# A change to a kernel

A Trainium2 kernel in Tile for eight cores. Each change is traced through the code before it is run; then its result is given, and at the end why.

## The inputs

From the reference program:

~~~python
kernel_name = 'mk_seq_preln_d1_jaxref_r4_1837bf'
_drawn_inputs = setup_float32
def setup_float32(seed: int=0):
    np.random.seed(seed)
    _w = jnp.asarray
    def _L0_attn_setup():
        import jax, jax.numpy as jnp
        import numpy as np
        MAX_WAVELENGTH = 10000.0
        NEG_INF = -1000000000.0
        def apply_rope(x):
            S, D = (x.shape[1], x.shape[-1])
            inv_freq = 1.0 / MAX_WAVELENGTH ** (jnp.arange(0, D, 2, dtype=jnp.float32) / D)
            t = jnp.arange(S, dtype=jnp.float32)[:, None] * inv_freq[None, :]
            emb = jnp.concatenate([t, t], axis=-1)
            cos = jnp.cos(emb)[None, :, None, :].astype(x.dtype)
            sin = jnp.sin(emb)[None, :, None, :].astype(x.dtype)
            x1, x2 = jnp.split(x, 2, axis=-1)
            rotated = jnp.concatenate([-x2, x1], axis=-1)
            return x * cos + rotated * sin
        key = jax.random.key(0)
        k1, k2, k3 = jax.random.split(key, 3)
        B, S, dim = (2, 512, 256)
        x = jax.random.normal(k1, (B, S, dim), dtype=jnp.float32)
        w_qkv = jax.random.normal(k2, (dim, 3 * dim), dtype=jnp.float32) * dim ** (-0.5)
        w_proj = jax.random.normal(k3, (dim, dim), dtype=jnp.float32) * dim ** (-0.5)
        b_proj = jnp.zeros((dim,), dtype=jnp.float32)
        return {'x': x, 'w_qkv': w_qkv, 'w_proj': w_proj, 'b_proj': b_proj}
    _L0_attn_in = _L0_attn_setup()
    def _L0_ffn_setup():
        import jax, jax.numpy as jnp
        import numpy as np
        INPUT_SIZE = 256
        OUTPUT_SIZE = 256
        key = jax.random.key(0)
        kx, kt, kp, ktn, kpn = jax.random.split(key, 5)
        x = jax.random.normal(kx, (8, 512, INPUT_SIZE), dtype=jnp.float32)
        theta = jax.random.normal(kt, (INPUT_SIZE, OUTPUT_SIZE), dtype=jnp.float32) * 0.02
        phi = jax.random.normal(kp, (INPUT_SIZE, OUTPUT_SIZE), dtype=jnp.float32) * 0.02
        theta_noise = jax.random.normal(ktn, (INPUT_SIZE, OUTPUT_SIZE), dtype=jnp.float32) * 0.01
        phi_noise = jax.random.normal(kpn, (INPUT_SIZE, OUTPUT_SIZE), dtype=jnp.float32) * 0.01
        return {'x': x, 'theta': theta, 'phi': phi, 'theta_noise': theta_noise, 'phi_noise': phi_noise}
    _L0_ffn_in = _L0_ffn_setup()
    _d = {'L0_attn_x': _L0_attn_in['x'], 'L0_attn_w_qkv': _L0_attn_in['w_qkv'], 'L0_attn_w_proj': _L0_attn_in['w_proj'], 'L0_attn_b_proj': _L0_attn_in['b_proj'], 'L0_ffn_theta': _L0_ffn_in['theta'], 'L0_ffn_phi': _L0_ffn_in['phi'], 'L0_ffn_theta_noise': _L0_ffn_in['theta_noise'], 'L0_ffn_phi_noise': _L0_ffn_in['phi_noise']}
    _x0 = _d['L0_attn_x']
    _d['L0_attn_x'] = jax.random.normal(jax.random.fold_in(jax.random.key(0), 1), (4, 2048, 256), dtype=_x0.dtype)
    del _x0
    return _d
def setup_float32(seed=0):
    import zlib
    import numpy as np
    out = dict(_drawn_inputs(seed))
    spreads = {'L0_attn_b_proj': (0.0, 0.1)}
    factors = {'L0_ffn_theta': 8.0, 'L0_ffn_theta_noise': 8.0}
    for name, (base, spread) in spreads.items():
        noise = np.random.default_rng([zlib.crc32(name.encode()), seed]).standard_normal(out[name].shape)
        drawn = base * np.exp(spread * noise) if base else spread * noise
        out[name] = jnp.asarray(drawn.astype(out[name].dtype))
    for name, factor in factors.items():
        out[name] = (out[name] * factor).astype(out[name].dtype)
    return out
def setup_inputs():
    return {k: jnp.asarray(v).astype(jnp.bfloat16) for k, v in setup_float32(0).items()}
~~~

## The kernel

This version passes the check below. Parts that the changes do not touch are left out, as marked.

~~~python
from contextlib import ExitStack
import numpy as np
import concourse.bass as bass
from concourse import mybir
from concourse.replica_groups import get_cc_xor_peer_info
FP32 = mybir.dt.float32
BF16 = mybir.dt.bfloat16
I32 = mybir.dt.int32
ACT = mybir.ActivationFunctionType
ALU = mybir.AluOpType
ENG = mybir.EngineType
S = 2048
D = 256
H = 16
HD = 16
NCH = 4
TWO_PI = 6.283185307179586
SUM_LO = 1e-20
SUM_HI = 1e20
def input_shard_spec():
    return {"L0_attn_x": (("core_a", "core_b"), None, None)}
def _tables():
# ... lines 23 to 26 left out
    ext = np.tile(np.concatenate([np.cos(ang), np.sin(ang)], 0), (4, 1)).astype(bf)
    own = np.stack([ext[:, p::2] for p in range(2)])
    k = np.arange(128)[:, None]
    j = np.arange(64)[None, :]
    mask = np.stack([2 * j + p >= k for p in range(2)]).astype(bf)
    qpos = 2 * np.arange(256).reshape(2, 128).T[:, :, None]
    mask2 = np.stack([np.arange(512)[None, None, :] <= qpos + p for p in range(2)]).astype(bf)
# ... lines 34 to 38 left out
    early = np.concatenate([np.eye(128), ssum, sel], 1).astype(bf)
    return ext, own, mask, mask2, early
def kernel(tc, ins, outs):
    nc = tc.nc
# ... lines 43 to 52 left out
    early_d = nc.inline_tensor(early_np, name="early_tab")
    with (
        tc.sbuf_pool(name="const", bufs=1) as cst,
        tc.sbuf_pool(name="work", bufs=2) as wk,
        tc.sbuf_pool(name="pt", bufs=8) as ptp,
        tc.psum_pool(name="spool", bufs=3) as sps,
        tc.psum_pool(name="accp", bufs=1) as accps,
        tc.psum_pool(name="bgp", bufs=1) as bgps,
        ExitStack() as stack,
    ):
        stack.enter_context(tc.manual_schedule(engines={ENG.Activation, ENG.PE, ENG.DVE, ENG.Pool}))
        xs = [cst.tile([128, 4, D], BF16, name=f"xs{c}") for c in range(NCH)]
        rope = [cst.tile([128, 512], BF16, name=f"rope{c}") for c in range(NCH)]
        ropeq = [cst.tile([128, 256], BF16, name=f"ropeq{c}") for c in range(NCH)]
        early_sb = cst.tile([128, 260], BF16, name="early_sb")
        ident, ssum, sel = early_sb[:, 0:128], early_sb[:, 128:256], early_sb[:, 256:260]
        mask = cst.tile([128, 64], BF16, name="mask")
        mask2 = cst.tile([128, 2, 512], BF16, name="mask2")
        w_sb = cst.tile([128, 2, 3 * D], BF16, name="w_sb")
        wp_sb = cst.tile([128, 4, D], BF16, name="wp_sb")
        b_sb = cst.tile([1, D], BF16, name="b_sb")
        bb_sb = cst.tile([128, D], BF16, name="bb_sb")
        onec = cst.tile([128, 1], BF16, name="onec")
        nc.vector.memset(onec[:], 1.0)
        ones = cst.tile([1, 128], BF16, name="ones")
        nc.vector.memset(ones[:], 1.0)
        th = cst.tile([128, 4, 2, D], BF16, name="th")
        xown = cst.tile([128, 8, D], BF16, name="xown")
        zero = cst.tile([128, 512], BF16, name="zero")
        nc.vector.memset(zero[:], 0.0)
        mhalf = cst.tile([128, 4], FP32, name="mhalf")
# ... lines 84 to 86 left out
        def load_x(c, n=1):
            w = 4 // n
            for i in range(n):
                nc.sync.dma_start(
                    out=xs[c][:, i * w : i * w + w, :], in_=xv[:, 4 * c + i * w : 4 * c + i * w + w, :]
                )
        def load_rope(c):
            nc.sync.dma_start(out=rope[c][:], in_=rope_d[:, c * 512 : c * 512 + 512])
            nc.sync.dma_start(
                out=ropeq[c][:],
                in_=own_d[bass.ds(par, 1), :, c * 256 : c * 256 + 256].rearrange("q p n -> (q p) n"),
            )
        def load_x0(eng, i):
            eng.dma_start(out=xs[0][:, 2 * i : 2 * i + 2, :], in_=xv[:, 2 * i : 2 * i + 2, :])
# ... lines 101 to 105 left out
        for i, nm in enumerate(["L0_ffn_theta", "L0_ffn_theta_noise", "L0_ffn_phi", "L0_ffn_phi_noise"]):
            eng = nc.sync if i < 2 else nc.scalar
            eng.dma_start(out=th[:, i, :, :], in_=ins[nm].rearrange("(k p) n -> p k n", p=128))
        nc.scalar.dma_start(out=w_sb[:, :, 512:768], in_=wv3[:, :, 512:768])
        nc.scalar.preload_act_table_set("trig_and_small")
        par = nc.sync.partition_id() % 2
        parpe = nc.tensor.partition_id() % 2
        load_rope(0)
        nc.sync.dma_start(out=mask[:], in_=mask_d[bass.ds(par, 1), :, :].rearrange("q p n -> (q p) n"))
        for c in range(1, NCH):
            load_x(c)
            load_rope(c)
        nc.sync.dma_start(out=xown[:], in_=xo[bass.ds(par, 1), :, :, :].rearrange("q r t d -> (q r) t d"))
        nc.sync.dma_start(out=mask2[:], in_=mask2_d[bass.ds(par, 1), :, :, :].rearrange("q p t n -> (q p) t n"))
        warm = sps.tile([128, 2, 512], FP32, name="s")
        for i in range(8):
            nc.tensor.matmul(warm[:, i % 2, :], lhsT=zero[:, 0:128], rhs=zero[:], start=True, stop=True)
        wext = cst.tile([128, 2, 32, 32], BF16, name="wext")
        def expand_w():
            for kt in range(2):
                wv = w_sb[:, kt, 0:512].rearrange("p (h d) -> p h d", d=16)
                nc.vector.tensor_copy(wext[:, kt, :, 0:16], wv)
                nc.vector.tensor_copy(wext[:, kt, :, 24:32], wv[:, :, 0:8])
                nc.vector.tensor_scalar(wext[:, kt, :, 16:24], wv[:, :, 8:16], -1.0, None, ALU.mult)
        def wx(kind, kt, g):
            return wext[:, kt, 16 * kind + 4 * g : 16 * kind + 4 * g + 4, :].rearrange("p h d -> p (h d)")
        cs = cst.tile([128, 2, 2, D], BF16, name="cs")
        tf = [wk.tile([128, 512], FP32, name=f"tf{k}", bufs=1) for k in range(2)]
        tn = [wk.tile([128, 512], I32, name=f"tn{k}", bufs=1) for k in range(2)]
        half = wk.tile([128, 512], FP32, name="half", bufs=1)
        ang = {}
        def angle_sum():
            ang["ps"] = ps = sps.tile([128, 2, 512], FP32, name="s")
            for k in range(2):
                for j in range(2):
                    nc.tensor.matmul(
                        ps[:, k, :],
                        lhsT=ident,
                        rhs=th[:, 2 * k + j, :, :].rearrange("p a n -> p (a n)"),
                        start=j == 0,
                        stop=j == 1,
                    )
        def angle_round(k):
            nc.scalar.activation(tn[k][:], ang["ps"][:, k, :], ACT.Copy, scale=1.0 / TWO_PI)
        def angle_wrap(k):
            nc.vector.scalar_tensor_tensor(tf[k][:], tn[k][:], -TWO_PI, ang["ps"][:, k, :], ALU.mult, ALU.add)
        def angle_sin(k):
            if k == 0:
                nc.scalar.activation(half[:], tf[0][:], ACT.Sin, scale=0.5)
            else:
                nc.scalar.activation(cs[:, :, 1, :], tf[1][:].rearrange("p (a n) -> p a n", a=2), ACT.Sin)
        def angle_cos():
            h2 = half[:].rearrange("p (a n) -> p a n", a=2)
            nc.vector.scalar_tensor_tensor(cs[:, :, 0, :], h2, 2.0, h2, ALU.mult, ALU.mult)
        def load_late_weights():
            nc.gpsimd.memset(wp_sb[:], 0.0)
            for h in range(4):
                nc.gpsimd.dma_start(
                    out=wp_sb[32 * h : 32 * h + 16, :, :],
                    in_=wproj.rearrange("(g h d) n -> h d g n", g=4, h=4)[h],
                )
            nc.gpsimd.dma_start(out=b_sb[:], in_=bproj.rearrange("(o n) -> o n", o=1))
            nc.gpsimd.dma_start(out=bb_sb[:], in_=bproj.rearrange("(o n) -> o n", o=1).broadcast_to([128, D]))
        xnT = [cst.tile([128, 2, 512], BF16, name=f"xnT{c}") for c in range(NCH)]
        kx = [cst.tile([128, 4, 512], BF16, name=f"kx{c}") for c in range(NCH)]
        qx = [cst.tile([128, 4, 256], BF16, name=f"qx{c}") for c in range(NCH)]
        vx = [cst.tile([128, 4, H, 32], BF16, name=f"vx{c}") for c in range(NCH)]
        rbuf = cst.tile([128, 4, 8, 2, D], BF16, name="rbuf")
        def ln_stats(src, n, tag):
            st = wk.tile([128, n, 6], FP32, name=f"st{tag}")
            mv = wk.tile([128, n, 2], FP32, name=f"mv{tag}")
            for i in range(n):
                nc.vector.bn_stats(st[:, i, :], src(i))
            for i in range(n):
                nc.vector.bn_aggr(mv[:, i, :], st[:, i, :])
            rs = wk.tile([128, n], FP32, name=f"rs{tag}")
            nc.gpsimd.tensor_scalar(rs[:], mv[:, :, 1], 1e-5, None, ALU.add)
            nc.gpsimd.tensor_tensor(rs[:], rs[:], mhalf[:, 0:n], ALU.pow)
            return mv, rs
        def sbank(dt=FP32):
            return sps.tile([128, 2, 512] if dt == FP32 else [128, 2, 1024], dt, name="s")
        turn = [0]
        def bank(early, dt=FP32):
            turn[0] += 1
            if early and turn[0] % 2:
                return sbank(dt)[:, 0, :]
            return bgps.tile([128, 512] if dt == FP32 else [128, 1024], dt, name="bg")[:]
        def prep_tasks(c, early):
            xn = wk.tile([128, 4, D], BF16, name="xn")
            qe = wk.tile([128, 4, 256], BF16, name="qe")
            sv = {}
            def stats():
                sv["s"] = ln_stats(lambda i: xs[c][:, i, :], 4, "a")
            def apply():
                mv, rs = sv["s"]
                for i in range(4):
                    eng = nc.vector if c == 0 or (c == 1 and i < 2) else nc.gpsimd
                    eng.tensor_scalar(
                        xn[:, i, :], xs[c][:, i, :], mv[:, i, 0:1], rs[:, i : i + 1], ALU.subtract, ALU.mult
                    )
            def vinit():
                nc.gpsimd.memset(vx[c][:, :, :, 17:32], 0.0)
                nc.gpsimd.memset(vx[c][:, :, :, 16:17], 1.0)
            def tr():
                tp = bank(early, BF16).rearrange("p (a t n) -> p a t n", a=2, t=4)
                for dt in range(2):
                    for t in range(4):
                        nc.tensor.transpose(tp[:, dt, t, :], xn[:, t, dt * 128 : dt * 128 + 128], ident)
                flat = xnT[c][:].rearrange("p a n -> p (a n)")
                src = tp.rearrange("p a t n -> p (a t n)")
                (nc.scalar.copy if c == 1 else nc.vector.tensor_copy)(flat, src)
            def k_mm(g, dst=None):
                sv["k"] = kp = bank(early) if dst is None else dst
                for dt in range(2):
                    nc.tensor.matmul(kp, lhsT=wx(1, dt, g), rhs=xnT[c][:, dt, :], start=dt == 0, stop=dt == 1)
            def k_mul(g):
                nc.vector.tensor_mul(kx[c][:, g, :], sv["k"], rope[c][:])
            def k(g):
                k_mm(g)
                k_mul(g)
            def q1(gp):
# ... lines 227 to 236 left out
                nc.vector.tensor_mul(
                    qe[:, 2 * gp : 2 * gp + 2, :],
                    qp.rearrange("p (b n) -> p b n", b=2),
                    ropeq[c][:].unsqueeze(1).broadcast_to([128, 2, 256]),
                )
            def q2(gp):
                qs = bank(early)
                nc.tensor.matmul(
                    qs,
                    lhsT=ssum,
                    rhs=qe[:, 2 * gp : 2 * gp + 2, :].rearrange("p g n -> p (g n)"),
                    start=True,
                    stop=True,
                )
                dst = qx[c][:, 2 * gp : 2 * gp + 2, :].rearrange("p g n -> p (g n)")
                if (c, gp) in ((0, 1), (1, 0)):
                    nc.scalar.copy(dst, qs)
                else:
                    nc.vector.tensor_copy(dst, qs)
            def v_mm(tp, dst=None):
                sv["v"] = vp = bank(early) if dst is None else dst
                for t in range(2):
                    for dt in range(2):
                        nc.tensor.matmul(
                            vp[:, t * 256 : t * 256 + 256],
                            lhsT=xnT[c][:, dt, (2 * tp + t) * 128 : (2 * tp + t) * 128 + 128],
                            rhs=w_sb[:, dt, 512:768],
                            start=dt == 0,
                            stop=dt == 1,
                        )
            def v_copy(tp):
                nc.vector.tensor_copy(
                    vx[c][:, 2 * tp : 2 * tp + 2, :, 0:16], sv["v"].rearrange("p (b h d) -> p b h d", b=2, d=16)
                )
            def v(tp):
                v_mm(tp)
                v_copy(tp)
            return dict(stats=stats, apply=apply, vinit=vinit, tr=tr, k=k, k_mm=k_mm, k_mul=k_mul, q1=q1, q2=q2, v=v, v_mm=v_mm, v_copy=v_copy)
        ob = {}
        on = {}
        acc2 = accps.tile([128, 2, 256], FP32, name="acc")
        def attn_steps(c, g):
            steps = []
            for jp in range(2 * c):
                steps.append([(2 * jp, 256, 0), (2 * jp + 1, 256, 256)])
            steps.append([(4 * c, 256, 0), (4 * c + 1, 192, 256), (4 * c + 3, 64, 448)])
            steps.append([(4 * c + 2, 128, 0)])
            nseg = sum(len(s) for s in steps)
            res = []
            seen = 0
            if g == 0:
                ob[c] = wk.tile([128, 4, 256], BF16, name="ob")
            for step in steps:
                width = step[-1][2] + step[-1][1]
                pts = []
                def score(hp, step=step, width=width, pts=pts):
                    if True:
                        sp = sbank()
                        for kb, w, col in step:
                            for hh in range(2):
                                r0 = 32 * (2 * hp + hh)
                                nc.tensor.matmul(
                                    sp[:, hh, col : col + w],
                                    lhsT=kx[kb // 4][r0 : r0 + 32, g, (kb % 4) * 128 : (kb % 4) * 128 + 128],
                                    rhs=qx[c][r0 : r0 + 32, g, 256 - w : 256],
                                    start=True,
                                    stop=True,
                                    tile_position=(r0, 0),
                                )
                        pt = ptp.tile([128, 2, 512], BF16, name="pt")
                        nc.scalar.activation(pt[:, :, 0:width], sp[:, :, 0:width], ACT.Exp, scale=0.25)
                        pts.append(pt)
                def maskit(step=step, pts=pts):
                    for pt in pts:
                        if step[0][0] == 4 * c:
                            p2 = pt[:].rearrange("p h (s n) -> p h s n", s=2)[:, :, :, 0:64]
                            nc.vector.tensor_tensor(
                                p2, p2, mask[:].unsqueeze(1).unsqueeze(1).broadcast_to([128, 2, 2, 64]), ALU.mult
                            )
                            p1 = pt[:, :, 448:512]
                            nc.vector.tensor_tensor(p1, p1, mask[:].unsqueeze(1).broadcast_to([128, 2, 64]), ALU.mult)
                        elif step[0][0] == 4 * c + 2:
                            p1 = pt[:, :, 0:64]
                            nc.vector.tensor_tensor(p1, p1, mask[:].unsqueeze(1).broadcast_to([128, 2, 64]), ALU.mult)
                def value(step=step, pts=pts, seen=seen):
                    acc = acc2[:, g % 2, :]
                    for i, (kb, w, col) in enumerate(step):
                        for h in range(4):
                            nc.tensor.matmul(
                                acc[32 * h : 32 * h + 32, 256 - w : 256],
                                lhsT=vx[kb // 4][:, kb % 4, 4 * g + h, :],
                                rhs=pts[h // 2][:, h % 2, col : col + w],
                                start=seen + i == 0,
                                stop=seen + i == nseg - 1,
                                tile_position=(0, 32 * h),
                                skip_group_check=True,
                            )
                    if seen + len(step) == nseg:
                        if c == NCH - 1 and g == 3:
                            for t in range(2):
                                nc.vector.tensor_copy(
                                    ob[c][:, g, t * 128 : t * 128 + 128], acc[:, t * 128 : t * 128 + 128]
                                )
                        else:
                            nc.vector.tensor_copy(ob[c][:, g, :], acc)
                res.append((score, maskit, value))
                seen += len(step)
            return res
        okay = cst.tile([128, 2, 16], BF16, name="okay")
        nc.gpsimd.memset(okay[:], 1.0)
        def check_sums(rec):
            n = rec.shape[2]
            ok = okay[:, :, 0:n]
            for lim, op in ((1.0 / SUM_HI, ALU.is_ge), (1.0 / SUM_LO, ALU.is_le)):
                eq = wk.tile([128, 2, 16], BF16, name="eq")
                nc.gpsimd.tensor_scalar(eq[:, :, 0:n], rec, lim, None, op)
                nc.gpsimd.tensor_tensor(ok, ok, eq[:, :, 0:n], ALU.mult)
        flag = cst.tile([1, 16], I32, name="flag")
        nc.gpsimd.memset(flag[:], 0)
        flags = cst.tile([1, 8, 16], I32, name="flags")
        nc.gpsimd.memset(flags[:], 0)
        idle = cst.tile([1, 16], BF16, name="idle")
        idles = cst.tile([1, 8, 16], BF16, name="idles")
        nc.gpsimd.memset(idles[:], 0.0)
        anyflag = cst.tile([1, 1], I32, name="anyflag")
        us = {}
        def unsafe_min():
            us["red"] = red = wk.tile([128, 1], BF16, name="red")
            nc.vector.tensor_reduce(red[:], okay[:].rearrange("p t h -> p (t h)"), mybir.AxisListType.X, ALU.min)
        def unsafe_last(rec):
            lim = wk.tile([128, 2, 4], BF16, name="lim", bufs=1)
            eq = wk.tile([128, 2, 4], BF16, name="eql", bufs=1)
            num = wk.tile([128, 1], FP32, name="num", bufs=1)
            nc.vector.tensor_scalar(lim[:], rec[:], 1.0 / SUM_HI, 1.0 / SUM_LO, ALU.max, ALU.min)
            nc.vector.scalar_tensor_tensor(eq[:], lim[:], 1.0, rec[:], ALU.mult, ALU.is_equal, accum_out=num[:])
            nc.vector.scalar_tensor_tensor(us["red"][:], num[:], 7.5, us["red"][:], ALU.is_ge, ALU.mult)
        def unsafe_flag(cnt):
            nc.tensor.matmul(cnt, lhsT=us["red"][:], rhs=onec[:], start=True, stop=True)
            nc.vector.tensor_scalar(flag[:, 0:1], cnt, 127.5, None, ALU.is_lt)
        def share_flag():
            cc = col["cc"]
            cc.remote_dma_broadcast_einops(flags[:], flag[:], remote_sem=cc.sems[-1], repeat="R p f -> S p R f")
            cc.wait_inc(cc.sems[-1], 16, acquire=[flags[:]])
        def any_flag():
            nc.vector.tensor_reduce(anyflag[:], flags[:, :, 0], mybir.AxisListType.X, ALU.max)
        def redo(c, t):
            acc = wk.tile([128, 4, 128], BF16, name="redo_o", bufs=1)
            sc = wk.tile([128, 2048], FP32, name="redo_s", bufs=1)
            pr = wk.tile([128, 2048], BF16, name="redo_p", bufs=1)
            neg = wk.tile([128, 512], FP32, name="half", bufs=1)
            nk = 512 * c + 512
            nc.vector.tensor_scalar(neg[:], mask2[:, t, :], -1.0, 1e30, ALU.add, ALU.mult)
            for g in range(4):
                for h in range(4):
                    r0 = 32 * h
                    for j in range(c + 1):
                        sp = bank(False)
                        nc.tensor.matmul(
                            sp,
                            lhsT=qx[c][r0 : r0 + 32, g, t * 128 : t * 128 + 128],
                            rhs=kx[j][r0 : r0 + 32, g, :],
                            start=True,
                            stop=True,
                            tile_position=(r0, 0),
                        )
                        dst = sc[:, j * 512 : j * 512 + 512]
                        if j < c:
                            nc.vector.tensor_copy(dst, sp)
                        else:
                            nc.vector.tensor_mul(dst, sp, mask2[:, t, :])
                            nc.vector.tensor_add(dst, dst, neg[:])
                    mx = wk.tile([128, 1], FP32, name="redo_x")
                    nc.vector.tensor_reduce(mx[:], sc[:, 0:nk], mybir.AxisListType.X, ALU.max)
                    nc.vector.tensor_scalar(mx[:], mx[:], -0.25, None, ALU.mult)
                    ls = wk.tile([128, 1], FP32, name="redo_l")
                    nc.scalar.activation(
                        pr[:, 0:nk], sc[:, 0:nk], ACT.Exp, bias=mx[:, 0:1], scale=0.25, accum_out=ls[:]
                    )
                    nc.vector.reciprocal(ls[:], ls[:])
                    nc.vector.tensor_scalar(pr[:, 0:nk], pr[:, 0:nk], ls[:, 0:1], None, ALU.mult)
                    op = bank(False)
                    for j in range(c + 1):
                        tp = sbank(BF16)[:, 0, 0:512]
                        for b in range(4):
                            col = j * 512 + b * 128
                            nc.tensor.transpose(tp[:, b * 128 : b * 128 + 128], pr[:, col : col + 128], ident)
                        pT = wk.tile([128, 512], BF16, name="redo_t")
                        nc.vector.tensor_copy(pT[:], tp)
                        for b in range(4):
                            nc.tensor.matmul(
                                op[r0 : r0 + 32, 0:128],
                                lhsT=vx[j][:, b, 4 * g + h, :],
                                rhs=pT[:, b * 128 : b * 128 + 128],
                                start=j == 0 and b == 0,
                                stop=j == c and b == 3,
                                tile_position=(0, r0),
                            )
                    nc.vector.tensor_copy(acc[r0 : r0 + 32, g, :], op[r0 : r0 + 32, 0:128])
            again = finish(c, t, acc)
            for k in ("proj", "center", "flip", "ffn", "total", "root", "close"):
                again[k]()
        def fallback():
            val = nc.values_load(anyflag[0:1, 0:1], min_val=0, max_val=1)
            with tc.If(val != 0, preferred_fallthrough_block=False):
                cc = col["cc"]
                nc.gpsimd.memset(rbuf[0:1].rearrange("p b t q d -> p (b t q) d")[:, :, 0:1], 0.0)
                nc.gpsimd.tensor_copy(idle[:], rbuf[0:1, 0, 0, 0, 0:16])
                cc.remote_dma_broadcast_einops(idles[:], idle[:], remote_sem=cc.sems[5], repeat="R p f -> S p R f")
                cc.wait_inc(cc.sems[5], 16, acquire=[idles[:]], block_collective=True)
                nc.gpsimd.tensor_copy(rbuf[0:1, 0, :, 0, 0:1], idles[0:1, :, 0:1])
                for c in range(NCH):
                    for t in range(2):
                        redo(c, t)
                send(4, range(8), nc.gpsimd)
        tok = [slice(t * 128, t * 128 + 128) for t in range(2)]
        def row_sums(dst, c, gs):
            for t in range(2):
                for i, g in enumerate(gs):
                    nc.tensor.matmul(
                        dst[:, t, 4 * i : 4 * i + 4], lhsT=ob[c][:, g, tok[t]], rhs=sel, start=True, stop=True
                    )
        def spread_rec(dst, rec, i, t):
            for h in range(4):
                nc.tensor.matmul(
                    dst[32 * h : 32 * h + 32, :],
                    lhsT=rec[:, t, 4 * i + h : 4 * i + h + 1].broadcast_to([128, 32]),
                    rhs=ident,
                    start=True,
                    stop=True,
                    tile_position=(0, 32 * h),
                )
        def norm(c, gs):
            st = {}
            def n1():
                n = 4 * len(gs)
                lp = bank(False)[:, 0:32].rearrange("p (t h) -> p t h", t=2)
                row_sums(lp, c, gs)
                st["rec"] = rec = wk.tile([128, 2, 16], BF16, name="rec")
                with nc.allow_low_precision("bf16 like the probabilities"):
                    nc.vector.reciprocal(rec[:, :, 0:n], lp[:, :, 0:n])
                check_sums(rec[:, :, 0:n])
            def n2(gp):
                if gp[0] == 0:
                    on[c] = wk.tile([128, 4, 256], BF16, name="on")
                bp = bank(False)
                for i, g in enumerate(gp):
                    for t in range(2):
                        spread_rec(bp[:, i * 256 + t * 128 : i * 256 + t * 128 + 128], st["rec"], g, t)
                n = len(gp)
                nc.vector.tensor_mul(
                    on[c][:, gp[0] : gp[0] + n, :],
                    bp[:, 0 : 256 * n].rearrange("p (g n) -> p g n", g=n),
                    ob[c][:, gp[0] : gp[0] + n, :],
                )
            return n1, n2
        def finish(c, t, again=None):
            st = {}
            tt = 2 * c + t
            def proj(gs=range(4)):
                if gs[0] == 0:
                    st["pp"] = bank(False)[:, 0:256]
                    nc.tensor.matmul(st["pp"], lhsT=ones[:], rhs=b_sb[:], start=True, stop=False)
                for g in gs:
                    nc.tensor.matmul(
                        st["pp"],
                        lhsT=on[c][:, g, t * 128 : t * 128 + 128] if again is None else again[:, g, :],
                        rhs=wp_sb[:, g, :],
                        start=False,
                        stop=g == 3,
                    )
            def center():
                st["x1"] = x1 = wk.tile([128, D], FP32, name=f"x1{t}")
                nc.vector.tensor_add(x1[:], st["pp"], xown[:, tt, :])
                bs = wk.tile([128, 6], FP32, name=f"bs{t}")
                mv = wk.tile([128, 2], FP32, name=f"mw{t}")
                nc.vector.bn_stats(bs[:], x1[:])
                nc.vector.bn_aggr(mv[:], bs[:])
                st["xc"] = xc = wk.tile([128, D], BF16, name=f"xc{t}")
                nc.vector.tensor_scalar(xc[:], x1[:], mv[:, 0:1], None, ALU.subtract)
                st["rs"] = rs = wk.tile([128, 1], FP32, name=f"rt{t}")
                nc.gpsimd.tensor_scalar(rs[:], mv[:, 1:2], 1e-5, None, ALU.add)
                nc.gpsimd.tensor_tensor(rs[:], rs[:], mhalf[:, 0:1], ALU.pow)
            def flip():
                tp = bank(False, BF16)[:, 0:256]
                for dt in range(2):
                    nc.tensor.transpose(tp[:, dt * 128 : dt * 128 + 128], st["xc"][:, dt * 128 : dt * 128 + 128], ident)
                st["xT"] = wk.tile([128, 2, 128], BF16, name=f"xT{t}")
                nc.vector.tensor_copy(st["xT"][:].rearrange("p a n -> p (a n)"), tp)
            def ffn():
                fp = bank(False)
                for dt in range(2):
                    nc.tensor.matmul(
                        fp,
                        lhsT=st["xT"][:, dt, :],
                        rhs=cs[:, dt].rearrange("p a n -> p (a n)"),
# ... lines 532 to 534 left out
                st["sq"] = sq = wk.tile([128, 512], FP32, name=f"sq{t}", bufs=1)
                f = wk.tile([128, 512], FP32, name="f", bufs=1)
                nc.vector.tensor_copy(f[:], fp)
                nc.gpsimd.tensor_tensor(sq[:], f[:], f[:], ALU.mult)
            def total():
                st["v"] = v = wk.tile([128, D], FP32, name=f"v{t}", bufs=1)
                nc.vector.scalar_tensor_tensor(
                    v[:], st["sq"][:, 0:256], 1e-30, st["sq"][:, 256:512], ALU.max, ALU.add
                )
            def root():
                v = st["v"]
                nc.scalar.activation(v[:], v[:], ACT.Ln)
                nc.scalar.activation(v[:], v[:], ACT.Exp, scale=0.5)
            def close():
                nc.vector.scalar_tensor_tensor(
                    rbuf[:, 0, tt, 0, :], st["v"][:], st["rs"][:, 0:1], st["x1"][:], ALU.mult, ALU.add
                )
            return dict(proj=proj, center=center, flip=flip, ffn=ffn, total=total, root=root, close=close)
        wpc = cst.tile([128, 4, D], BF16, name="wpc")
        xb = cst.tile([128, 2, D], FP32, name="xb")
        xcT = cst.tile([128, 2, 2, 128], BF16, name="xcT")
        def center_weights():
            ws = wk.tile([128, 4], FP32, name="ws", bufs=1)
            nc.vector.tensor_reduce(ws[:], wp_sb[:], mybir.AxisListType.X, ALU.add)
            nc.vector.tensor_scalar(ws[:], ws[:], 1.0 / D, None, ALU.mult)
            for g in range(4):
                nc.gpsimd.tensor_scalar(wpc[:, g, :], wp_sb[:, g, :], ws[:, g : g + 1], None, ALU.subtract)
        xcs = {}
        def add_own():
            for t in range(2):
                nc.gpsimd.tensor_tensor(xb[:, t, :], xown[:, 6 + t, :], bb_sb[:], ALU.add)
        def center_own():
            st = wk.tile([128, 2, 6], FP32, name="st_own", bufs=1)
            mv = wk.tile([128, 2, 2], FP32, name="mv_own", bufs=1)
            xcs["x"] = xc = wk.tile([128, 4, D], BF16, name="xn")
            for t in range(2):
                nc.vector.bn_stats(st[:, t, :], xb[:, t, :])
            for t in range(2):
                nc.vector.bn_aggr(mv[:, t, :], st[:, t, :])
                nc.gpsimd.tensor_scalar(xc[:, t, :], xb[:, t, :], mv[:, t, 0:1], None, ALU.subtract)
        def flip_own():
            tp = bank(False, BF16)[:, 0:512].rearrange("p (t a n) -> p t a n", t=2, a=2)
            for t in range(2):
                for dt in range(2):
                    nc.tensor.transpose(tp[:, t, dt, :], xcs["x"][:, t, dt * 128 : dt * 128 + 128], ident)
            nc.vector.tensor_copy(xcT[:], tp)
        class Tail:
            def __init__(self):
                self.st = [{}, {}]
            def flipped(self, t, gs):
                if gs[0] == 0 and t == 0:
                    self.pT = bank(False).rearrange("p (t a n) -> p t a n", t=2, a=2)
                for dt in range(2):
                    for g in gs:
                        nc.tensor.matmul(
                            self.pT[:, t, dt, :],
                            lhsT=wpc[:, g, dt * 128 : dt * 128 + 128],
                            rhs=on[3][:, g, t * 128 : t * 128 + 128],
                            start=t + dt + g == 0,
                            stop=g == 3,
                            skip_group_check=True,
                        )
            def direct(self, t, gs):
                for g in gs:
                    nc.tensor.matmul(
                        acc2[:, t, :],
                        lhsT=on[3][:, g, t * 128 : t * 128 + 128],
                        rhs=wp_sb[:, g, :],
                        start=t + g == 0,
                        stop=g == 3,
                        skip_group_check=True,
                    )
            def squares(self, t):
                self.st[t]["sqx"] = sqx = wk.tile([128, 2, 128], BF16, name="sqx")
                nc.scalar.activation(sqx[:], self.st[t]["xT"][:], ACT.Square)
            def spread(self, t):
                var = lp[:, 1, t : t + 1]
                for dt in range(2):
                    nc.tensor.matmul(
                        var, lhsT=self.st[t]["sqx"][:, dt, :], rhs=onec[:], start=dt == 0, stop=dt == 1
                    )
                self.st[t]["rs"] = rs = wk.tile([128, 1], FP32, name=f"rt{t}")
                nc.vector.tensor_scalar(rs[:], var, 1.0 / D, 1e-5, ALU.mult, ALU.add)
                nc.vector.reciprocal(rs[:], rs[:])
            def evac(self, t):
                self.st[t]["xT"] = xT = wk.tile([128, 2, 128], BF16, name=f"xT{t}")
                nc.vector.tensor_add(xT[:], self.pT[:, t], xcT[:, t])
            def ffn(self, t):
                fp = self.fp[t]
                for dt in range(2):
                    nc.tensor.matmul(
                        fp,
                        lhsT=self.st[t]["xT"][:, dt, :],
                        rhs=cs[:, dt].rearrange("p a n -> p (a n)"),
                        start=dt == 0,
                        stop=dt == 1,
                    )
            def square(self, t):
                self.st[t]["sq"] = sq = wk.tile([128, 512], FP32, name=f"sq{t}", bufs=1)
                nc.scalar.activation(sq[:], self.fp[t], ACT.Square)
            def total(self, t):
                sq = self.st[t]["sq"]
                self.st[t]["v"] = v = wk.tile([128, D], FP32, name=f"v{t}", bufs=1)
                nc.vector.scalar_tensor_tensor(v[:], sq[:, 0:256], 1e-30, sq[:, 256:512], ALU.max, ALU.add)
            def root(self, t):
                v = self.st[t]["v"]
                nc.scalar.activation(v[:], v[:], ACT.Sqrt, scale=self.st[t]["rs"][:, 0:1])
            def close(self, t):
                nc.vector.tensor_add(rbuf[:, 0, 6 + t, 0, :], self.st[t]["v"][:], self.st[t]["x1"][:])
            def resid(self, t):
                self.st[t]["x1"] = x1 = wk.tile([128, D], FP32, name=f"x1{t}")
                nc.vector.tensor_add(x1[:], acc2[:, t, :], xb[:, t, :])
        T = Tail()
        ov = out.rearrange("b (t r q) d -> r b t (q d)", q=2, r=128)
        col = {}
        def open_collective():
            col["cc"] = stack.enter_context(
                tc.collective(replica_groups=[list(range(8))], shared_outs=[rbuf[:], flags[:], idles[:]], sems=7)
            )
        n_inc = 0
        for r in range(1, 8):
            n_inc += bin(get_cc_xor_peer_info(r, r).peer_dma_mask).count("1")
        def send(i, ts, eng=nc.sync):
            cc = col["cc"]
            for arm in tc.SwitchCoreId([ENG.Pool, ENG.SP]):
                r = arm.logical % 8
                if r == 0:
                    if i == 0:
                        cc.wait_entry_barrier(synchronizes=[rbuf[:], flags[:], idles[:]])
                    cc.wait_inc(cc.sems[i], n_inc * len(ts), acquire=[rbuf[:, :, ts[0] : ts[-1] + 1]])
                    for t in ts:
                        eng.dma_start(
                            out=ov[:, :, t, :], in_=rbuf[:, :, t].rearrange("p b q d -> p b (q d)")
                        )
                else:
                    to = get_cc_xor_peer_info(arm.logical, r, node_id_4=arm.node_id_4)
                    for t in ts:
                        cc.remote_dma(
                            rbuf[:, r // 2, t, r % 2, :],
                            rbuf[:, 0, t, 0, :],
                            remote_sem=cc.sems[i],
                            pid=to.peer_pid,
                            routing_id=to.peer_routing_id,
                            dma_engine_mask=to.peer_dma_mask,
                        )
        P = [prep_tasks(c, c < 2) for c in range(NCH)]
        F = [[finish(c, t) for t in range(2)] for c in range(NCH - 1)]
# ... lines 682 to 698 left out
        P[0]["k_mul"](0)
        nc.scalar.preload_act_table_set("natural_log_exp_and_others")
        P[0]["q2"](0)
        P[0]["v_copy"](0)
        P[1]["vinit"]()
        N = {c: norm(c, [0, 1, 2, 3]) for c in range(3)}
        N3 = norm(3, [0, 1, 2])
        def fin(c, key):
            for t in range(2):
                F[c][t][key]()
        def f1(c, t):
            F[c][t]["proj"]()
            F[c][t]["center"]()
# ... lines 712 to 784 left out
                19: [(F[2][0], "flip")],
                20: [(F[2][1], "flip")],
                21: [(F[2][0], "ffn")],
                22: [(F[2][1], "ffn")],
                25: [(fin, 2, "total")],
                26: [(N3[0],)],
                27: [(N3[1], [0, 1]), (fin, 2, "root")],
                28: [(N3[1], [2])],
                29: [(fin, 2, "close"), (send, 1, range(4, 6)), (T.flipped, 0, range(3))],
                30: [(T.flipped, 1, range(3)), (unsafe_min,)],
            },
        }
        flow = []
        for c in range(NCH):
            i = 0
            for g in range(4):
                for step in attn_steps(c, g):
                    flow.append((step, plan[c].get(i, [])))
                    i += 1
        for i, (step, tasks) in enumerate(flow):
            step[0](0)
            step[0](1)
            for f in tasks:
                if isinstance(f[0], dict):
                    f[0][f[1]](*f[2:])
                else:
                    f[0](*f[1:])
            if i >= 1:
                flow[i - 1][0][1]()
            if i >= 2:
                flow[i - 2][0][2]()
        flow[-2][0][2]()
        flow[-1][0][1]()
        flow[-1][0][2]()
        lp = sbank()
        T.fp = [sbank()[:, 0, :] for t in range(2)]
        sums = lp[:, 0, 0:8].rearrange("p (t h) -> p t h", t=2)
        rec = wk.tile([128, 2, 4], BF16, name="rec3", bufs=1)
        nc.scalar.preload_act_table_set("sqrt_and_others")
        row_sums(sums, 3, [3])
        with nc.allow_low_precision("bf16 like the probabilities"):
            nc.vector.reciprocal(rec[:], sums)
        for t in range(2):
            spread_rec(T.fp[t][:, 0:128], rec, 0, t)
            nc.vector.tensor_mul(on[3][:, 3, tok[t]], T.fp[t][:, 0:128], ob[3][:, 3, tok[t]])
        T.direct(0, range(3))
        T.direct(1, [0])
        T.flipped(0, [3])
        T.evac(0)
        T.squares(0)
        T.direct(1, [1, 2])
        unsafe_last(rec)
        T.ffn(0)
        T.square(0)
        T.spread(0)
        T.flipped(1, [3])
        T.evac(1)
        T.squares(1)
        T.total(0)
        T.root(0)
        T.direct(0, [3])
        unsafe_flag(lp[0:1, 0, 256:257])
        share_flag()
        T.resid(0)
        T.ffn(1)
        T.square(1)
# ... lines 851 to 862 left out
~~~

## The check

Each version is built for the chip and then run in the instruction-level simulator with its race detector on. The run must end, and the outputs must be finite and agree with the reference within bounds. A version can fail by a data race, a semaphore race, a deadlock, NaN or inf, wrong values, a read of memory that it has not written, or a refusal by the build. The simulator fills memory that was never written with NaN and refuses most reads of bytes that still belong to an earlier tile. Tile gives a tile its slot at its first write; tiles of one tag take their slots in the order in which the code first writes them, while other ready work may be reordered; a deadlock over slots is found when the kernel is built. The race detector takes semaphore waits and drains, with what follows from them, as order. Queue order serves between TensorE's matmuls and transposes, except in the row-tile case below; on another engine it does not order a compute instruction's write after an earlier compute instruction's read, whatever the distance. It also counts as data races, when nothing orders them, two engines on one PSUM bank and 32-partition quadrant, reads included; two matmuls from different row tiles of one tiling mode into one bank and quadrant; and two Pool instructions in which different Q7 cores both read or both write the same 16 partitions, the cores being counted from each operand's start partition. A wait on an engine's compute instruction covers its earlier compute instructions. Most reads of SBUF or PSUM bytes last written under another tensor's name are refused, padding included.

## Change 1, to the kernel above

~~~diff
--- before.py
+++ after.py
@@ -274,6 +274,7 @@
             return dict(stats=stats, apply=apply, vinit=vinit, tr=tr, k=k, k_mm=k_mm, k_mul=k_mul, q1=q1, q2=q2, v=v, v_mm=v_mm, v_copy=v_copy)
         ob = {}
         on = {}
+        tok = [slice(t * 128, t * 128 + 128) for t in range(2)]
         acc2 = accps.tile([128, 2, 256], FP32, name="acc")
         def attn_steps(c, g):
             steps = []
@@ -289,14 +290,16 @@
             for step in steps:
                 width = step[-1][2] + step[-1][1]
                 pts = []
-                def score(hp, step=step, width=width, pts=pts):
-                    if True:
+                narrow = step[0][0] == 4 * c + 2
+                def score(step=step, width=width, pts=pts, narrow=narrow):
+                    for hp in range(1 if narrow else 2):
                         sp = sbank()
+                        cols = lambda h, col, w: sp[:, 0, h * 128 : h * 128 + w] if narrow else sp[:, h % 2, col : col + w]
                         for kb, w, col in step:
-                            for hh in range(2):
-                                r0 = 32 * (2 * hp + hh)
+                            for h in range(4) if narrow else range(2 * hp, 2 * hp + 2):
+                                r0 = 32 * h
                                 nc.tensor.matmul(
-                                    sp[:, hh, col : col + w],
+                                    cols(h, col, w),
                                     lhsT=kx[kb // 4][r0 : r0 + 32, g, (kb % 4) * 128 : (kb % 4) * 128 + 128],
                                     rhs=qx[c][r0 : r0 + 32, g, 256 - w : 256],
                                     start=True,
@@ -304,41 +307,42 @@
                                     tile_position=(r0, 0),
                                 )
                         pt = ptp.tile([128, 2, 512], BF16, name="pt")
-                        nc.scalar.activation(pt[:, :, 0:width], sp[:, :, 0:width], ACT.Exp, scale=0.25)
+                        nw = slice(0, 1) if narrow else slice(0, 2)
+                        nc.scalar.activation(pt[:, nw, 0:512], sp[:, nw, 0:512], ACT.Exp, scale=0.25)
                         pts.append(pt)
-                def maskit(step=step, pts=pts):
-                    for pt in pts:
-                        if step[0][0] == 4 * c:
+                def maskit(step=step, pts=pts, narrow=narrow):
+                    if narrow:
+                        p1 = pts[0][:, 0, :].rearrange("p (h n) -> p h n", h=4)[:, :, 0:64]
+                        nc.vector.tensor_tensor(p1, p1, mask[:].unsqueeze(1).broadcast_to([128, 4, 64]), ALU.mult)
+                    elif step[0][0] == 4 * c:
+                        for pt in pts:
                             p2 = pt[:].rearrange("p h (s n) -> p h s n", s=2)[:, :, :, 0:64]
                             nc.vector.tensor_tensor(
                                 p2, p2, mask[:].unsqueeze(1).unsqueeze(1).broadcast_to([128, 2, 2, 64]), ALU.mult
                             )
                             p1 = pt[:, :, 448:512]
                             nc.vector.tensor_tensor(p1, p1, mask[:].unsqueeze(1).broadcast_to([128, 2, 64]), ALU.mult)
-                        elif step[0][0] == 4 * c + 2:
-                            p1 = pt[:, :, 0:64]
-                            nc.vector.tensor_tensor(p1, p1, mask[:].unsqueeze(1).broadcast_to([128, 2, 64]), ALU.mult)
-                def value(step=step, pts=pts, seen=seen):
+                def value(step=step, pts=pts, seen=seen, narrow=narrow):
                     acc = acc2[:, g % 2, :]
                     for i, (kb, w, col) in enumerate(step):
                         for h in range(4):
                             nc.tensor.matmul(
                                 acc[32 * h : 32 * h + 32, 256 - w : 256],
                                 lhsT=vx[kb // 4][:, kb % 4, 4 * g + h, :],
-                                rhs=pts[h // 2][:, h % 2, col : col + w],
+                                rhs=pts[0][:, 0, h * 128 : h * 128 + w]
+                                if narrow
+                                else pts[h // 2][:, h % 2, col : col + w],
                                 start=seen + i == 0,
                                 stop=seen + i == nseg - 1,
                                 tile_position=(0, 32 * h),
                                 skip_group_check=True,
                             )
-                    if seen + len(step) == nseg:
-                        if c == NCH - 1 and g == 3:
-                            for t in range(2):
-                                nc.vector.tensor_copy(
-                                    ob[c][:, g, t * 128 : t * 128 + 128], acc[:, t * 128 : t * 128 + 128]
-                                )
-                        else:
-                            nc.vector.tensor_copy(ob[c][:, g, :], acc)
+                    if c == NCH - 1 and g == 3:
+                        if step[0][0] >= 4 * c:
+                            sl = tok[1 if narrow else 0]
+                            nc.vector.tensor_copy(ob[c][:, g, sl], acc[:, sl])
+                    elif narrow:
+                        nc.vector.tensor_copy(ob[c][:, g, :], acc)
                 res.append((score, maskit, value))
                 seen += len(step)
             return res
@@ -448,9 +452,8 @@
                     for t in range(2):
                         redo(c, t)
                 send(4, range(8), nc.gpsimd)
-        tok = [slice(t * 128, t * 128 + 128) for t in range(2)]
-        def row_sums(dst, c, gs):
-            for t in range(2):
+        def row_sums(dst, c, gs, ts=range(2)):
+            for t in ts:
                 for i, g in enumerate(gs):
                     nc.tensor.matmul(
                         dst[:, t, 4 * i : 4 * i + 4], lhsT=ob[c][:, g, tok[t]], rhs=sel, start=True, stop=True
@@ -802,8 +805,7 @@
                     flow.append((step, plan[c].get(i, [])))
                     i += 1
         for i, (step, tasks) in enumerate(flow):
-            step[0](0)
-            step[0](1)
+            step[0]()
             for f in tasks:
                 if isinstance(f[0], dict):
                     f[0][f[1]](*f[2:])
~~~

### Trace

1. The diff, hunk by hunk.
- `tok` moves up to before `acc2`; it is a list of two Python slices.
- `score` loses its `hp` argument and loops internally. A `narrow` flag marks the step `4 * c + 2`. A narrow step uses one `sp` slot (tag "s", three slots) and one `pt` slot (tag "pt", eight slots), with head `h` in columns `h * 128`. The Exp takes `nw` and columns 0:512.
- `maskit` gets a four-head branch for the narrow tile.
- `value` reads `pts[0][:, 0, h * 128 : h * 128 + w]` when narrow. For `c == NCH - 1 and g == 3` the copy of `acc` is split over two steps.
- `row_sums` gains `ts=range(2)`.
- The flow calls `step[0]()` once.

2. Names and closures. Does `cols` bind the right `sp`? The lambda looks `sp` up when it is called, and it is called inside the same `hp` iteration, before `sp` is rebound. `narrow`, `step` and `pts` are default arguments, while `c` and `g` come from the `attn_steps` call. `tok` is defined before any `value` runs, and `row_sums` and the last lines still find it. The printed callers of `row_sums` pass no `ts`, so they keep both tokens. This closes.

3. Shapes of a wide step. For `c = 0`, `g = 0` the first step is `[(0,256,0),(1,192,256),(3,64,448)]`, so `width` is 448 + 64 = 512. For `c = 1` the first step is `[(0,256,0),(1,256,256)]`, also 512. The Exp over `sp[:, 0:2, 0:512]` therefore covers exactly the columns written: 0:256, 256:448 and 448:512 in both banks. No unwritten PSUM column is read.

4. Shapes of a narrow step. The step is `[(4c+2,128,0)]`, so `w` = 128. Heads 0 to 3 write columns 0:128, 128:256, 256:384 and 384:512 of `sp[:, 0, :]`. The Exp with `nw = slice(0, 1)` reads `sp[:, 0:1, 0:512]`, all written, and fills `pt[:, 0:1, 0:512]`. `pt[:, 1, :]` stays unwritten. Is it read? `value` takes `pts[0][:, 0, ...]` and `maskit` takes `pts[0][:, 0, :]`, so no.

5. Mask operands. `pts[0][:, 0, :].rearrange("p (h n) -> p h n", h=4)` is `[128, 4, 128]`, cut to `[128, 4, 64]`. `mask[:].unsqueeze(1).broadcast_to([128, 4, 64])` has the same shape. Both are BF16 in SBUF from partition 0, legal on VectorE, and the first 64 columns per head are those masked before. This closes.

6. The banks of the narrow scores. One `sp` is `[128, 2, 512]` FP32: each of its two planes is 512 × 4 = 2048 bytes, one whole bank. Before the change, the pair `hh` = 0, 1 wrote `sp[:, 0]` and `sp[:, 1]`, and the other pair used another `sp`, so each bank of a score tile received a single row tile. That held across `kb` as well: in a wide step, bank 0 of `hp = 0` receives only `r0 = 0` three times. The wide branch keeps this through `sp[:, h % 2, col : col + w]`, for `hp = 1` with `h = 2, 3` in planes 0 and 1.

7. Now the narrow branch by hand, `c = 0`, `g = 0`, `kb = 2`:
- `h = 0`: `r0 = 0`, `tile_position=(0, 0)`, output `sp[:, 0, 0:128]`.
- `h = 1`: `r0 = 32`, `tile_position=(32, 0)`, output `sp[:, 0, 128:256]`.
- `h = 2`: `r0 = 64`, output `sp[:, 0, 256:384]`.
- `h = 3`: `r0 = 96`, output `sp[:, 0, 384:512]`.

The stationary operand is `kx[0][r0 : r0 + 32, g, 256:384]`, 32 rows by 128 columns, so every output covers 128 partitions and all four quadrants. Four different row tiles of one tiling mode write one bank in every quadrant. The columns are disjoint, but that does not separate the accesses: the rule goes by bank and quadrant.

8. Does anything order those four? No instruction stands between them in the loop, so nothing waits on one before issuing the next. The Trainium skill's PSUM page states that different row tiles cannot access the same bank at the same time and that software must synchronise them; it reports error 1004 at 4 or more fp32 columns per matmul, and here there are 128. The TensorE page shows matmuls of different row groups starting about 4 ns apart, so they really overlap. Tile gives two TensorE instructions only queue order, which is not enough across row tiles. The check counts such a pair as a data race. The finding stands, and it recurs for every `c` and `g`.

9. `first_mm` effects. Each of the four has `start=True` and clears the written-bits of the whole bank. Each is a single-matmul group with `stop=True`, and nothing accumulates later in that bank, so no sum is lost.

10. The split copy for `c = 3`, `g = 3`. The step beginning at block 12 copies `acc[:, 0:128]`. Later writes to `acc` come only from the narrow `value`, at `256 - w` = 128 to 256. Columns 0:128 are final by then. The narrow step copies 128:256 after its four matmuls. VectorE reads the same bank as the following TensorE writes, but Tile's bank-level tracking orders two engines inside one tensor, here `acc2`. Both halves of `ob[3][:, 3]` are written before `row_sums(sums, 3, [3])`. For other groups, `narrow` is the last step, matching the old `seen + len(step) == nseg`.

11. Slots. `spool` holds 3 × 2 banks, plus one for `acc` and one for `bg`: eight banks, unchanged. A narrow step now takes one "s" and one "pt" slot instead of two each, and `value` runs two steps behind, so at most six "pt" tiles are live out of eight. No deadlock appears.

12. Left out are lines 682 to 698, 712 to 784 and 851 to 862; the printed flow loop alone calls `step[0]`. Weighing: the only fault found is step 7, and it is met at the first narrow step of chunk 0, on every schedule, since no wait lies between the four matmuls. Shapes and operands give no earlier refusal. The forecast is a data race, a PSUM bank conflict between row tiles at `cols(h, col, w)`.

Verdict before the run: it fails with a data race (chance of passing: 4 in 100).

### Result

The version failed with a data race.

~~~text
concourse.bass_interp.WorkerRaceCondition: Worker process crashed during simulation: 1 (exit code 1), 2 (exit code 1), 3 (exit code 1), 4 (exit code 1), 5 (exit code 1), 6 (exit code 1), 7 (exit code 1), 8 (exit code 1)
Worker 1 raised bass_rust.PsumBankConflict: PSUM bank conflict (core 0): PE WRITE(s_325) and the earlier PE WRITE(s_325) both use PSUM bank 4, partitions 0-31, and nothing orders them: the earlier instruction is PE instruction #100 and engine PE is only synchronized with PE instructions through #74. PSUM collision: two Tensor Engine matmuls from different row tiles (stationary operands at SBUF partitions 0 and 32, tiling mode 32x128) write the same PSUM bank quadrant (partitions 0-127 and 0-127) without ordering. The PE array runs different row tiles of one tiling mode concurrently; on trn2 th [cut]
Prior Instruction I-326 :  PE Matmult wait:S[Activation_88]>=5 out=[dt.float32@s_325_set:[[1024, 128], [1, 128]]] in=[dt.bfloat16@qx0_195_set+128:[[1024, 32], [1, 128]], dt.bfloat16@kx0_191_set+256:[[2048, 32], [1, 128]]] start_tensor_calc=True stop_tensor_calc=True tile_size=(32, 128) tile_position=(0, 0) ldweights=False  layer=timed_kernel
Current Instruction I-327 :  PE Matmult out=[dt.float32@s_325_set+128:[[1024, 128], [1, 128]]] in=[dt.bfloat16@qx0_195_set+32896:[[1024, 32], [1, 128]], dt.bfloat16@kx0_191_set+65792:[[2048, 32], [1, 128]]] start_tensor_calc=True stop_tensor_calc=True tile_size=(32, 128) tile_position=(32, 0) ldweights=False  layer=timed_kernel
Prior Instruction Traceback:
File "kernel.py", line 808, in kernel
step[0]()
File "kernel.py", line 301, in score
nc.tensor.matmul(
~~~

## Trying a fix

Steps 7 and 8 found this: I-326 and I-327 are heads 0 and 1, row tiles (0, 0) and (32, 0), both in plane 0 of `s_325`, bank 4. The repair gives each row tile its own bank; `pt` stays packed. The message is cut.

~~~diff
--- before.py
+++ after.py
@@ -293,12 +293,11 @@
                 narrow = step[0][0] == 4 * c + 2
                 def score(step=step, width=width, pts=pts, narrow=narrow):
-                    for hp in range(1 if narrow else 2):
+                    for hp in range(2):
                         sp = sbank()
-                        cols = lambda h, col, w: sp[:, 0, h * 128 : h * 128 + w] if narrow else sp[:, h % 2, col : col + w]
                         for kb, w, col in step:
-                            for h in range(4) if narrow else range(2 * hp, 2 * hp + 2):
-                                r0 = 32 * h
+                            for hh in range(2):
+                                r0 = 32 * (2 * hp + hh)
                                 nc.tensor.matmul(
-                                    cols(h, col, w),
+                                    sp[:, hh, col : col + w],
                                     lhsT=kx[kb // 4][r0 : r0 + 32, g, (kb % 4) * 128 : (kb % 4) * 128 + 128],
                                     rhs=qx[c][r0 : r0 + 32, g, 256 - w : 256],
@@ -307,8 +306,12 @@
                                     tile_position=(r0, 0),
                                 )
-                        pt = ptp.tile([128, 2, 512], BF16, name="pt")
-                        nw = slice(0, 1) if narrow else slice(0, 2)
-                        nc.scalar.activation(pt[:, nw, 0:512], sp[:, nw, 0:512], ACT.Exp, scale=0.25)
-                        pts.append(pt)
+                        if hp == 0 or not narrow:
+                            pt = ptp.tile([128, 2, 512], BF16, name="pt")
+                            pts.append(pt)
+                        if narrow:
+                            dst = pt[:, 0, hp * 256 : hp * 256 + 256].rearrange("p (h n) -> p h n", h=2)
+                        else:
+                            dst = pt[:, :, 0:width]
+                        nc.scalar.activation(dst, sp[:, :, 0:width], ACT.Exp, scale=0.25)
                 def maskit(step=step, pts=pts, narrow=narrow):
                     if narrow:
~~~

Each score bank again receives one row tile before its Exp releases the slot. A narrow step returns to two "s" slots and two Exps of 2 × 128 columns, filling columns 0:256 and 256:512 of one `pt`, which `maskit` and `value` already expect. Only written PSUM is read. The remaining risk is the split copy of `acc` for the last group, which the first fault hid; its columns 0:128 are final at that step. Chance of passing: 90 in 100.

The patched version passed the check.

The run confirms that the row-tile conflict is gone and that the packed `pt`, the four-head mask and the split copy pass together; the patched version was not run on a chip. The patch cures the fault by giving each row tile its own bank. It gives up one part of the change: a narrow step again uses two score tiles and two Exps. No hunk was tested alone.

## Why change 1 failed

Two matmuls from different row tiles of one tiling mode may not access one PSUM bank and quadrant unless something orders them, and queue order is no such order; the Trainium skill's PSUM page leaves that order to software. Before the change, the `hh` plane of `sp` and a separate `sp` per pair kept one row tile to a bank. The fault is not one of the simulator alone: the skill reports error 1004 at this width.

The trace in hindsight. Steps 6 to 8 decided it: the banks of the old layout, the four outputs by hand, then the missing order.

Four sentences are too wide. Step 6's "three times" holds for the diagonal wide step only; a wide step before the diagonal has two blocks, so `r0 = 0` writes its bank twice. Step 9's "nothing accumulates later in that bank" holds for the score tile only: the banks of tag "s" are used again, and `T.ffn` accumulates in `sbank()[:, 0, :]`, though it opens its own group with `start=dt == 0`, so no sum is lost there either. Step 10 says that later writes to `acc` come only from the narrow `value`; `T.direct(1, [0])` and `T.direct(1, [1, 2])` also write `acc2[:, 1, :]`, though after both copies in the code, so the split copy still reads what it should. Step 12's list of left-out lines is incomplete: shorter gaps, such as lines 227 to 236, are also marked.

Step 8's remark on Tile's queue order is borne out by the first run, which stopped at that pair. That run had got through the build, where a deadlock over slots is found, so step 11's conclusion held for the failing version; the patched version takes two "s" slots and still one "pt" slot per narrow step, and passed too. The first run ended before the split copy of step 10. The patched version keeps that copy and passed, which supports step 10's conclusion. Step 12 rests its "every schedule" on the printed loop, not on the left-out lines.

To carry over. When a change packs outputs of several row-tiled matmuls into fewer PSUM tiles, list the row tile and the bank of each matmul: two row tiles of one tiling mode in one bank and quadrant need an order between them beyond queue order, even at disjoint columns.
